# Retiming of the lead-in rounds before the recurrence: PE filler matmuls, V evacuation and the cell-state clear

A Trainium2 kernel in raw Bass, reviewed for correctness before it was run.

## The reference

~~~python
import numpy as np
import jax
import jax.numpy as jnp
def _softmax(x, axis=-1):
    return jax.nn.softmax(x, axis=axis)
def _gelu(x):
    return jax.nn.gelu(x, approximate=True)
def _silu(x):
    return jax.nn.silu(x)
def _sigmoid(x):
    return jax.nn.sigmoid(x)
def _layernorm(x, axis=-1, eps=1e-05):
    m = jnp.mean(x, axis=axis, keepdims=True)
    v = jnp.var(x, axis=axis, keepdims=True)
    return (x - m) / jnp.sqrt(v + eps)
def _scatter_add(tgt, idx, src, axis=0):
    return tgt.at[idx].add(src)
def _segment_sum(src, seg, n):
    return jax.ops.segment_sum(src, seg, n)
kernel_name = 'mk_conv_attn_hybrid_d2_conv_nhwc256_r4_432037'
def setup_inputs(seed: int=0):
    np.random.seed(seed)
    _w = jnp.asarray
    def _rec_inputs():
        import jax
        import jax.numpy as jnp
        _gk = jax.random.key(seed)
        x = -0.0002928 + 1 * jax.random.normal(jax.random.fold_in(_gk, 1), (4, 16, 16, 64), jnp.float32)
        return x
    x = _rec_inputs()
    def _L0_conv_setup():
        import jax, jax.numpy as jnp
        import numpy as np
        from jax import lax
        K_SIZE = 3
        STRIDE = 1
        PADDING = 1
        def _dcnv2(x, offset_w, offset_b, dcn_weight):
            k, stride, padding = (K_SIZE, STRIDE, PADDING)
            N, H, W, C = x.shape
            kk = k * k
            om = lax.conv_general_dilated(x, offset_w, window_strides=(stride, stride), padding='SAME', dimension_numbers=('NHWC', 'HWIO', 'NHWC')) + offset_b
            offset = om[..., :2 * kk]
            mask = jax.nn.sigmoid(om[..., 2 * kk:])
            oH = (H + 2 * padding - (k - 1)) // stride
            oW = (W + 2 * padding - (k - 1)) // stride
            pad_x = jnp.pad(x, ((0, 0), (padding, padding + 1), (padding, padding + 1), (0, 0)))
            base_y = jnp.arange(oH, dtype=x.dtype) * stride + padding
            base_x = jnp.arange(oW, dtype=x.dtype) * stride + padding
            kr = jnp.arange(k, dtype=x.dtype) - (k - 1) / 2.0
            inner_y = jnp.repeat(kr, k)
            inner_x = jnp.tile(kr, k)
            off_yx = offset.reshape(N, oH, oW, kk, 2)
            pos_y = base_y[None, :, None, None] + inner_y[None, None, None, :] + off_yx[..., 0]
            pos_x = base_x[None, None, :, None] + inner_x[None, None, None, :] + off_yx[..., 1]
            pos_y = jnp.clip(pos_y, 0.0, H + 2 * padding - 1.0)
            pos_x = jnp.clip(pos_x, 0.0, W + 2 * padding - 1.0)
            y1 = jnp.floor(pos_y)
            x1 = jnp.floor(pos_x)
            y1i = y1.astype(jnp.int32)
            x1i = x1.astype(jnp.int32)
            y2i = y1i + 1
            x2i = x1i + 1
            gather = jax.vmap(lambda px, yi, xi: px[yi, xi])
            v1 = gather(pad_x, y1i, x1i)
            v2 = gather(pad_x, y1i, x2i)
            v3 = gather(pad_x, y2i, x1i)
            v4 = gather(pad_x, y2i, x2i)
            lh = (pos_y - y1)[..., None]
            lw = (pos_x - x1)[..., None]
            hh = 1.0 - lh
            hw = 1.0 - lw
            value = (hh * hw * v1 + hh * lw * v2 + lh * hw * v3 + lh * lw * v4) * mask[..., None]
            value = jnp.transpose(value, (0, 1, 2, 4, 3)).reshape(N, oH, oW, C * kk)
            w = jnp.transpose(dcn_weight, (1, 2, 3, 0)).reshape(C * kk, -1)
            return jnp.einsum('nhwc,cf->nhwf', value, w)
        key = jax.random.key(seed)
        k1, k2, k3 = jax.random.split(key, 3)
        x = jax.random.normal(k1, (4, 16, 16, 64), dtype=jnp.float32)
        offset_w = jax.random.normal(k2, (3, 3, 64, 27), dtype=jnp.float32) * 0.01
        offset_b = jnp.zeros((1, 1, 1, 27), dtype=jnp.float32)
        dcn_weight = jax.random.normal(k3, (64, 64, 3, 3), dtype=jnp.float32) * 0.02
        return {'x': x, 'offset_w': offset_w, 'offset_b': offset_b, 'dcn_weight': dcn_weight}
    _L0_conv_all = _L0_conv_setup()
    _L0_conv_in = {k: v for k, v in _L0_conv_all.items() if k in ('offset_w', 'offset_b', 'dcn_weight')}
    del _L0_conv_all
    def _L1_attn_setup():
        import jax, jax.numpy as jnp
        import numpy as np
        H = 8
        HD = 32
        LN_EPS = 1e-05
        def _layernorm(x, g, b):
            m = jnp.mean(x, axis=-1, keepdims=True)
            v = jnp.mean(jnp.square(x - m), axis=-1, keepdims=True)
            return (x - m) * jax.lax.rsqrt(v + LN_EPS) * g + b
        key = jax.random.key(seed)
        ks = jax.random.split(key, 8)
        D, DFF = (64, 256)
        B, N = (8, 512)
        s = 0.02
        return {'x': jax.random.normal(ks[0], (B, N, D), jnp.float32), 'w_qkv': jax.random.normal(ks[1], (3 * H * HD, D), jnp.float32) * s, 'w_out': jax.random.normal(ks[2], (D, H * HD), jnp.float32) * s, 'b_out': jnp.zeros((D,), jnp.float32), 'w1': jax.random.normal(ks[3], (DFF, D), jnp.float32) * s, 'wv': jax.random.normal(ks[4], (DFF, D), jnp.float32) * s, 'w2': jax.random.normal(ks[5], (D, DFF), jnp.float32) * s, 'ln1_g': jnp.ones((D,), jnp.float32), 'ln1_b': jnp.zeros((D,), jnp.float32), 'ln2_g': jnp.ones((D,), jnp.float32), 'ln2_b': jnp.zeros((D,), jnp.float32)}
    _L1_attn_all = _L1_attn_setup()
    _L1_attn_in = {k: v for k, v in _L1_attn_all.items() if k in ('w_qkv', 'w_out', 'b_out', 'w1', 'wv', 'w2', 'ln1_g', 'ln1_b', 'ln2_g', 'ln2_b')}
    del _L1_attn_all
    def _L1_ffn_setup():
        import jax, jax.numpy as jnp
        import numpy as np
        from jax import lax
        key = jax.random.key(seed)
        B, T, I, H = (16, 512, 64, 64)
        ks = jax.random.split(key, 13)
        s = 1.0 / np.sqrt(H)
        def w(k, shape):
            return jax.random.uniform(k, shape, jnp.float32, -s, s)
        return {'x': jax.random.normal(ks[0], (B, T, I), jnp.float32), 'U_i': w(ks[1], (I, H)), 'V_i': w(ks[2], (H, H)), 'b_i': w(ks[3], (H,)), 'U_f': w(ks[4], (I, H)), 'V_f': w(ks[5], (H, H)), 'b_f': w(ks[6], (H,)), 'U_c': w(ks[7], (I, H)), 'V_c': w(ks[8], (H, H)), 'b_c': w(ks[9], (H,)), 'U_o': w(ks[10], (I, H)), 'V_o': w(ks[11], (H, H)), 'b_o': w(ks[12], (H,))}
    _L1_ffn_all = _L1_ffn_setup()
    _L1_ffn_in = {k: v for k, v in _L1_ffn_all.items() if k in ('U_i', 'V_i', 'b_i', 'U_f', 'V_f', 'b_f', 'U_c', 'V_c', 'b_c', 'U_o', 'V_o', 'b_o')}
    del _L1_ffn_all
    return {'x': x, 'L0_conv_offset_w': _L0_conv_in['offset_w'], 'L0_conv_offset_b': _L0_conv_in['offset_b'], 'L0_conv_dcn_weight': _L0_conv_in['dcn_weight'], 'L1_attn_w_qkv': _L1_attn_in['w_qkv'], 'L1_attn_w_out': _L1_attn_in['w_out'], 'L1_attn_b_out': _L1_attn_in['b_out'], 'L1_attn_w1': _L1_attn_in['w1'], 'L1_attn_wv': _L1_attn_in['wv'], 'L1_attn_w2': _L1_attn_in['w2'], 'L1_attn_ln1_g': _L1_attn_in['ln1_g'], 'L1_attn_ln1_b': _L1_attn_in['ln1_b'], 'L1_attn_ln2_g': _L1_attn_in['ln2_g'], 'L1_attn_ln2_b': _L1_attn_in['ln2_b'], 'L1_ffn_U_i': _L1_ffn_in['U_i'], 'L1_ffn_V_i': _L1_ffn_in['V_i'], 'L1_ffn_b_i': _L1_ffn_in['b_i'], 'L1_ffn_U_f': _L1_ffn_in['U_f'], 'L1_ffn_V_f': _L1_ffn_in['V_f'], 'L1_ffn_b_f': _L1_ffn_in['b_f'], 'L1_ffn_U_c': _L1_ffn_in['U_c'], 'L1_ffn_V_c': _L1_ffn_in['V_c'], 'L1_ffn_b_c': _L1_ffn_in['b_c'], 'L1_ffn_U_o': _L1_ffn_in['U_o'], 'L1_ffn_V_o': _L1_ffn_in['V_o'], 'L1_ffn_b_o': _L1_ffn_in['b_o']}
def reference(x, L0_conv_offset_w, L0_conv_offset_b, L0_conv_dcn_weight, L1_attn_w_qkv, L1_attn_w_out, L1_attn_b_out, L1_attn_w1, L1_attn_wv, L1_attn_w2, L1_attn_ln1_g, L1_attn_ln1_b, L1_attn_ln2_g, L1_attn_ln2_b, L1_ffn_U_i, L1_ffn_V_i, L1_ffn_b_i, L1_ffn_U_f, L1_ffn_V_f, L1_ffn_b_f, L1_ffn_U_c, L1_ffn_V_c, L1_ffn_b_c, L1_ffn_U_o, L1_ffn_V_o, L1_ffn_b_o):
    import jax
    import jax.numpy as jnp
    def _L0_conv_ref(x, offset_w, offset_b, dcn_weight):
        import jax, jax.numpy as jnp
        import numpy as np
        from jax import lax
        K_SIZE = 3
        STRIDE = 1
        PADDING = 1
        def _dcnv2(x, offset_w, offset_b, dcn_weight):
            k, stride, padding = (K_SIZE, STRIDE, PADDING)
            N, H, W, C = x.shape
            kk = k * k
            om = lax.conv_general_dilated(x, offset_w, window_strides=(stride, stride), padding='SAME', dimension_numbers=('NHWC', 'HWIO', 'NHWC')) + offset_b
            offset = om[..., :2 * kk]
            mask = jax.nn.sigmoid(om[..., 2 * kk:])
            oH = (H + 2 * padding - (k - 1)) // stride
            oW = (W + 2 * padding - (k - 1)) // stride
            pad_x = jnp.pad(x, ((0, 0), (padding, padding + 1), (padding, padding + 1), (0, 0)))
            base_y = jnp.arange(oH, dtype=x.dtype) * stride + padding
            base_x = jnp.arange(oW, dtype=x.dtype) * stride + padding
            kr = jnp.arange(k, dtype=x.dtype) - (k - 1) / 2.0
            inner_y = jnp.repeat(kr, k)
            inner_x = jnp.tile(kr, k)
            off_yx = offset.reshape(N, oH, oW, kk, 2)
            pos_y = base_y[None, :, None, None] + inner_y[None, None, None, :] + off_yx[..., 0]
            pos_x = base_x[None, None, :, None] + inner_x[None, None, None, :] + off_yx[..., 1]
            pos_y = jnp.clip(pos_y, 0.0, H + 2 * padding - 1.0)
            pos_x = jnp.clip(pos_x, 0.0, W + 2 * padding - 1.0)
            y1 = jnp.floor(pos_y)
            x1 = jnp.floor(pos_x)
            y1i = y1.astype(jnp.int32)
            x1i = x1.astype(jnp.int32)
            y2i = y1i + 1
            x2i = x1i + 1
            gather = jax.vmap(lambda px, yi, xi: px[yi, xi])
            v1 = gather(pad_x, y1i, x1i)
            v2 = gather(pad_x, y1i, x2i)
            v3 = gather(pad_x, y2i, x1i)
            v4 = gather(pad_x, y2i, x2i)
            lh = (pos_y - y1)[..., None]
            lw = (pos_x - x1)[..., None]
            hh = 1.0 - lh
            hw = 1.0 - lw
            value = (hh * hw * v1 + hh * lw * v2 + lh * hw * v3 + lh * lw * v4) * mask[..., None]
            value = jnp.transpose(value, (0, 1, 2, 4, 3)).reshape(N, oH, oW, C * kk)
            w = jnp.transpose(dcn_weight, (1, 2, 3, 0)).reshape(C * kk, -1)
            return jnp.einsum('nhwc,cf->nhwf', value, w)
        return _dcnv2(x, offset_w, offset_b, dcn_weight)
    def _L1_attn_ref(x, w_qkv, w_out, b_out, w1, wv, w2, ln1_g, ln1_b, ln2_g, ln2_b):
        import jax, jax.numpy as jnp
        import numpy as np
        H = 8
        HD = 32
        LN_EPS = 1e-05
        def _layernorm(x, g, b):
            m = jnp.mean(x, axis=-1, keepdims=True)
            v = jnp.mean(jnp.square(x - m), axis=-1, keepdims=True)
            return (x - m) * jax.lax.rsqrt(v + LN_EPS) * g + b
        B, N, D = x.shape
        scale = HD ** (-0.5)
        qkv = x @ w_qkv.T
        q, k, v = jnp.split(qkv, 3, axis=-1)
        def to_heads(t):
            return t.reshape(B, N, H, HD).transpose(0, 2, 1, 3)
        q, k, v = (to_heads(q), to_heads(k), to_heads(v))
        sim = jnp.einsum('bhid,bhjd->bhij', q, k) * scale
        attn = jax.nn.softmax(sim, axis=-1)
        o = jnp.einsum('bhij,bhjd->bhid', attn, v)
        o = o.transpose(0, 2, 1, 3).reshape(B, N, H * HD)
        y = o @ w_out.T + b_out
        x1 = _layernorm(y + x, ln1_g, ln1_b)
        ff = jax.nn.gelu(y @ w1.T, approximate=False) * (y @ wv.T)
        ff = ff @ w2.T
        return _layernorm(ff + x1, ln2_g, ln2_b)
    def _L1_ffn_ref(x, U_i, V_i, b_i, U_f, V_f, b_f, U_c, V_c, b_c, U_o, V_o, b_o):
        import jax, jax.numpy as jnp
        import numpy as np
        from jax import lax
        B, T, _ = x.shape
        H = U_i.shape[1]
        xt = jnp.swapaxes(x, 0, 1)
        xi = xt @ U_i + b_i
        xf = xt @ U_f + b_f
        xg = xt @ U_c + b_c
        xo = xt @ U_o + b_o
        h0 = jnp.zeros((B, H), x.dtype)
        c0 = jnp.zeros((B, H), x.dtype)
        def step(carry, xs):
            h, c = carry
            xi_t, xf_t, xg_t, xo_t = xs
            i_t = jax.nn.sigmoid(xi_t + h @ V_i)
            f_t = jax.nn.sigmoid(xf_t + h @ V_f)
            g_t = jnp.tanh(xg_t + h @ V_c)
            o_t = jax.nn.sigmoid(xo_t + h @ V_o)
            c_new = h * c + i_t * g_t
            h_new = o_t * jnp.tanh(c_new)
            return ((h_new, c_new), h_new)
        (_, _), hs = lax.scan(step, (h0, c0), (xi, xf, xg, xo))
        return jnp.swapaxes(hs, 0, 1)
    def _gn(v, G=32, eps=1e-05):
        B_, H_, W_, C_ = v.shape
        g = v.reshape(B_, H_, W_, G, C_ // G)
        m = jnp.mean(g, axis=(1, 2, 4), keepdims=True)
        s = jnp.var(g, axis=(1, 2, 4), keepdims=True)
        return ((g - m) / jnp.sqrt(s + eps)).reshape(v.shape)
    def _ln_c(v, eps=1e-06):
        m = jnp.mean(v, axis=-1, keepdims=True)
        s = jnp.var(v, axis=-1, keepdims=True)
        return (v - m) / jnp.sqrt(s + eps)
    def _ln_t(v, eps=1e-05):
        m = jnp.mean(v, axis=-1, keepdims=True)
        s = jnp.var(v, axis=-1, keepdims=True)
        return (v - m) / jnp.sqrt(s + eps)
    def _to_tokens(v):
        B_, H_, W_, C_ = v.shape
        return v.reshape(B_, H_ * W_, C_)
    def _from_tokens(t, like):
        return t.reshape(like.shape)
    x = x + _L0_conv_ref(_gn(x), L0_conv_offset_w, L0_conv_offset_b, L0_conv_dcn_weight)
    t = _to_tokens(x)
    t = t + _L1_attn_ref(_ln_t(t), L1_attn_w_qkv, L1_attn_w_out, L1_attn_b_out, L1_attn_w1, L1_attn_wv, L1_attn_w2, L1_attn_ln1_g, L1_attn_ln1_b, L1_attn_ln2_g, L1_attn_ln2_b)
    t = t + _L1_ffn_ref(_ln_t(t), L1_ffn_U_i, L1_ffn_V_i, L1_ffn_b_i, L1_ffn_U_f, L1_ffn_V_f, L1_ffn_b_f, L1_ffn_U_c, L1_ffn_V_c, L1_ffn_b_c, L1_ffn_U_o, L1_ffn_V_o, L1_ffn_b_o)
    x = _from_tokens(t, x)
    return x
_drawn_inputs = setup_inputs
def setup_inputs(seed=0):
    import zlib
    import numpy as np
    out = dict(_drawn_inputs(seed))
    spreads = {'L0_conv_offset_b': (0.0, 0.1),
     'L1_attn_b_out': (0.0, 0.1),
     'L1_attn_ln1_g': (1.0, 0.2),
     'L1_attn_ln1_b': (0.0, 0.1),
     'L1_attn_ln2_g': (1.0, 0.2),
     'L1_attn_ln2_b': (0.0, 0.1)}
    factors = {'L1_attn_w_qkv': 8.0,
     'L1_attn_w_out': 8.0,
     'L1_attn_w1': 8.0,
     'L1_attn_wv': 8.0,
     'L1_attn_w2': 8.0,
     'L1_ffn_U_i': 3.742,
     'L1_ffn_V_i': 8.0,
     'L1_ffn_b_i': 8.0,
     'L1_ffn_V_c': 7.553,
     'L1_ffn_b_c': 6.356,
     'L1_ffn_U_o': 3.56,
     'L1_ffn_V_o': 8.0,
     'L1_ffn_b_o': 8.0}
    for name, (base, spread) in spreads.items():
        noise = np.random.default_rng([zlib.crc32(name.encode()), seed]).standard_normal(out[name].shape)
        drawn = base * np.exp(spread * noise) if base else spread * noise
        out[name] = jnp.asarray(drawn.astype(out[name].dtype))
    for name, factor in factors.items():
        out[name] = (out[name] * factor).astype(out[name].dtype)
    return out
~~~

## The kernel before

This version passed the check below.

Parts that the change does not touch are left out, as marked.

~~~python
from contextlib import ExitStack
import numpy as np
import concourse.bass as bass
from concourse import mybir
F32 = mybir.dt.float32
BF16 = mybir.dt.bfloat16
ALU = mybir.AluOpType
ACT = mybir.ActivationFunctionType
AX = mybir.AxisListType
P = 128
B, SIDE, C = 4, 16, 64
N = SIDE * SIDE
TAPS = 9
OFFS = 3 * TAPS
HALVES = N // P
HEADS, HD = 8, 32
HG = HEADS * HD // P
HPG = HEADS // HG
DFF = 256
FT = DFF // P
TT = 32
NT = N // TT
STEPS = TT
HC = C // 2
CHUNK = 16
LEAD = 38
FIRST = -5
OUT_LAG = 2
GN_EPS = LN_EPS = 1e-5
COLS_LOAD = 5120
COLS_GROUPS = 4096
COLS_Z = 6144
COLS_HATS = 2048
COLS_LN = 11264
COLS_TURN = 256
COLS_TURNED = 2048
COLS_EARLY = 800
COLS_STEP = 1800
COLS_TABLE = 1500
K_ID, K_PAIR, K_MASK, K_BASE, K_GRID = 0, 128, 256, 260, 296
K_END = 312
CW_OW, CW_OB = 0, TAPS * 2 * OFFS
CW_END = CW_OB + 1
AW_QKV, AW_OUT, AW_W1, AW_WV = 0, 768, 768 + HG * C, 768 + HG * C + DFF
AW_W2 = AW_WV + DFF
AW_BO = AW_W2 + FT * C
AW_END = AW_BO + 1
LW_V, LW_U, LW_END = 0, 3 * C, 6 * C
VEC_BO, VEC_G1, VEC_B1, VEC_G2, VEC_B2 = range(5)
def hybrid_kernel(nc, x_fm2, x_fm, conv_w, dcn_w, attn_w, lstm_w, vecs, consts, out):
    ctx = ExitStack()
    with ctx:
        def sb(name, shape, dt=F32):
            return ctx.enter_context(nc.sbuf_tensor(name, shape, dt))
        def bank(name):
            return ctx.enter_context(nc.psum_tensor(name, [P, 512], F32))
        def sem(name):
            return ctx.enter_context(nc.semaphore(name))
        X2 = sb("X2", [P, 2, N])
        X = sb("X", [C, B, N])
        CW = sb("CW", [P, CW_END])
        DW = sb("DW", [P, 2, TAPS * C])
        AW = sb("AW", [P, AW_END])
        LW = sb("LW", [C + 1, LW_END])
        VEC = sb("VEC", [P, 5, C])
        K = sb("K", [P, K_END])
# ... lines 67 to 71 left out
        OW = CW[:, CW_OW:CW_OB].rearrange("p (t o) -> p t o", t=TAPS)
        OB = CW[0:2 * OFFS, CW_OB:CW_OB + 1]
# ... lines 74 to 79 left out
        XN = sb("XN", [P, 2, SIDE + 2, SIDE + 2])
        XC = sb("XC", [P, 2, N])
        OM = sb("OM", [2 * OFFS, 2, N])
        POS = sb("POS", [P, 2, B, TAPS, HALVES])
        MK = sb("MK", [P, B, TAPS, HALVES])
        HAT = sb("HAT", [P, 2, B, TAPS, HALVES, SIDE])
        A = sb("A", [P, 4, HALVES, N])
        AT = sb("AT", [P, 4, 2, HALVES, P])
        Z = sb("Z", [P, 2, B, TAPS, C])
# ... lines 89 to 93 left out
        Y = sb("Y", [P, NT, C])
        YB = sb("YB", [P, NT, C])
        TB = sb("TB", [P, NT, C])
        YF = sb("YF", [P, B, N])
        KF = sb("KF", [P, HG, B, N])
        V = sb("V", [P, B, HALVES, HEADS * HD])
        QB = sb("QB", [P, HG, B, HPG, TT])
# ... lines 101 to 103 left out
        E = sb("E", [P, 2, N])
        ET = sb("ET", [P, 2, HALVES, P])
        O = sb("O", [P, HG, B, TT])
        AY = sb("AY", [P, P])
# ... lines 108 to 110 left out
        GE = sb("GE", [P, FT, P])
        FF = sb("FF", [P, FT, P])
# ... lines 113 to 118 left out
        XT = sb("XT", [C + 1, NT, B, TT])
        VW = sb("VW", [P, 3, C])
        UW = sb("UW", [C + 1, 3, C])
        H = sb("H", [P, STEPS, B])
        HF = sb("HF", [C, B, TT])
        SA = sb("SA", [C, 2, B, 4])
        TO = sb("TO", [C, B])
        OUT = sb("OUT", [P, 2, C])
        scrap = sb("scrap", [1, 1])
        FB = sb("FB", [P, 512], BF16)
# ... lines 129 to 137 left out
        CS = b_o[C:P, 0:4 * B].rearrange("p (b q) -> p b q", q=4)
        TC = b_o[C:P, 4 * B:5 * B]
# ... lines 140 to 165 left out
        GROUPS = [(b, k) for b in range(B) for k in range(TAPS)]
        UNITS = [(hg, b) for hg in range(HG) for b in range(B)]
        NU = len(UNITS)
        LAST = NT * STEPS
        def start(m):
            return m * STEPS - LEAD
        def at(g):
            return [(m, g - start(m)) for m in range(NT) if FIRST <= g - start(m) < LEAD]
        def leaving(g):
            m, o = divmod(g - OUT_LAG, STEPS)
            return m - 1 if o == 0 and 1 <= m <= NT else None
        EVERY = range(start(0) + FIRST, LAST + OUT_LAG + 2)
        @block.sync
# ... lines 179 to 192 left out
        def _(pool):
# ... lines 194 to 227 left out
            for g in EVERY:
                for m, o in at(g):
                    if o in (24, 29, 32):
                        j = (24, 29, 32).index(o)
                        i = 3 * m + j + 1
                        pool.wait_ge(t_mv, i)
                        nc.gpsimd.tensor_scalar(rs[:, j, :], mv[:, j, 1:2], LN_EPS, None, ALU.add).then_inc(tp_link, 1)
                        pool.wait_ge(tp_link, i)
                        nc.gpsimd.tensor_tensor(rs[:, j, :], rs[:, j, :], half_neg[:, 0:1], ALU.pow).then_inc(t_rs, 1)
                if g > 0 and g % STEPS == 0 and g <= LAST:
                    m = g // STEPS - 1
                    if m >= 1:
# ... lines 240 to 245 left out
        def _(pe):
# ... lines 247 to 301 left out
            def gather(g):
                b, k = GROUPS[g]
                pe.wait_ge(at_sb, g + 1)
                if k == 0 and b >= 2:
                    pe.wait_ge(t0f_done, 2 * (b - 1))
                for pt in range(2):
# ... lines 308 to 363 left out
            def turn_probs(m, u):
                i = NU * m + u
                if u == 0:
                    pe.wait_ge(q_done, NU * (m + 1))
                elif i >= 1:
                    pe.wait_ge(et_sb, i)
                pe.wait_ge(e_norm, i + 1)
# ... lines 371 to 374 left out
            def weigh(m, u):
                hg, b = UNITS[u]
                i = NU * m + u
                pe.wait_ge(et_sb, i + 1)
                if i < B:
                    pe.wait_ge(v_sb, B)
                if u == 0 and m >= 1:
                    pe.wait_ge(o_done, NU * (m - 1) + HPG)
                if u == B and m >= 1:
                    pe.wait_ge(xt_done, m)
                if u == B and m >= 2:
                    pe.wait_ge(out_add, m - 1)
                for h in range(HALVES):
                    mm = nc.tensor.matmul(b_w[hg][:, P * b:P * (b + 1)], V[:, b, h, P * hg:P * (hg + 1)],
                                          ET[:, i % 2, h, :], start=(h == 0), stop=(h == HALVES - 1),
                                          skip_group_check=True)
                mm.then_inc(pv_mm, 1)
                return 4 * HALVES * P
            def project(m):
                pe.wait_ge(o_done, NU * (m + 1))
                for hg in range(HG):
                    nc.tensor.matmul(b_t[:, 0:C], O[:, hg, :, :].rearrange("p b t -> p (b t)"),
                                     AW[:, AW_OUT + C * hg:AW_OUT + C * (hg + 1)], start=(hg == 0), stop=(hg == HG - 1))
                for hg in range(HG):
                    mm = nc.tensor.matmul(b_t[0:C, P:2 * P], AW[:, AW_OUT + C * hg:AW_OUT + C * (hg + 1)],
                                          O[:, hg, :, :], start=(hg == 0), stop=(hg == HG - 1))
                mm.then_inc(y_mm, 1)
                return 4 * HG * 2 * P
            def widen(m):
                pe.wait_ge(ay_done, m + 1)
                pe.wait_ge(r_done, 2 * m + 1)
                for j in range(2 * FT):
                    mm = nc.tensor.matmul(b_t[:, P * j:P * (j + 1)], AW[:, AW_W1 + P * j:AW_W1 + P * (j + 1)],
                                          AY[:], start=True, stop=True)
                mm.then_inc(h_mm, 1)
                return 4 * 2 * FT * P
            def narrow(m):
                pe.wait_ge(ff_done, m + 1)
                for j in range(FT):
                    mm = nc.tensor.matmul(b_t[:, 0:C], FF[:, j, :], AW[:, AW_W2 + C * j:AW_W2 + C * (j + 1)],
                                          start=(j == 0), stop=(j == FT - 1))
                mm.then_inc(ff_mm, 1)
                return 4 * FT * P
            def turn_input(m):
                pe.wait_ge(ln3_done, m + 1)
                nc.tensor.transpose(b_t[0:C, 0:P], LN3[:], ident).then_inc(xt_mm, 1)
                return 2 * P
            def turn_states(m):
                pe.wait_ge(hf_done, 2 * (m + 1))
                pe.wait_ge(xt_done, min(m + 2, NT))
                nc.tensor.transpose(b_t[:, 0:C], HF[:].rearrange("p b s -> p (b s)"), ident[0:C, 0:C]).then_inc(out_mm, 1)
                return 2 * P
            def beside(g):
                cols = 0
                for m, o in at(g):
                    if o == FIRST:
                        cols += queries(m)
                    if m == 0 and o in (FIRST, FIRST + 1, 0, 1):
                        values((FIRST, FIRST + 1, 0, 1).index(o))
                    ahead = 2 if m == 0 else 0
                    if o + ahead in range(0, 2 * NU, 2):
                        cols += scores(m, (o + ahead) // 2)
                    if o in range(3, 3 + 2 * NU, 2):
                        cols += turn_probs(m, (o - 3) // 2)
                    if o in range(5, 5 + 2 * NU, 2):
                        cols += weigh(m, (o - 5) // 2)
                    if o == 22:
                        cols += project(m)
                    if o == 24:
                        cols += widen(m)
                    if o == 27:
                        cols += narrow(m)
                    if o == 34:
                        cols += turn_input(m)
                if leaving(g) is not None:
                    cols += turn_states(leaving(g))
                return cols
            def preload(s, gate, dst, width, off, first):
                m, c = divmod(s // CHUNK, STEPS // CHUNK)
                o = dst[0:C, 0:CHUNK * width].rearrange("p (s q) -> p s q", q=width)[:, :, off:off + B]
                r = XT[:, m, :, CHUNK * c:CHUNK * (c + 1)].rearrange("p b s -> p s b")
                nc.tensor.matmul(o, UW[:, gate, :], r, start=first, stop=True, skip_group_check=True)
            def preload_ig(s):
                if s >= 1:
                    pe.wait_ge(gates, s)
                pe.wait_ge(xt_done, s // STEPS + 1)
                preload(s, 0, b_ig, 2 * B, 0, True)
                preload(s, 1, b_ig, 2 * B, B, False)
            for g in EVERY:
                if g == 0:
                    pe.wait_ge(lw_done, 6)
                    pe.wait_ge(zeroed, 10)
                    preload_ig(0)
                if 0 <= g < LAST:
                    sc = g % CHUNK
                    if g >= 1:
                        pe.wait_ge(h_done, g)
                    for gate in range(2):
                        for r in (slice(0, HC), slice(HC, C)):
                            mm = nc.tensor.matmul(b_ig[r, 8 * sc + 4 * gate:8 * sc + 4 * gate + 4], VW[:, gate, r],
                                                  H[:, g % STEPS, :], start=False, stop=True, skip_group_check=True)
                    mm.then_inc(ig_mm, 1)
                    if sc == 0:
                        preload(g, 2, b_o, B, 0, True)
                    nc.tensor.matmul(b_o[0:C, 4 * sc:4 * sc + 4], VW[:, 2, :], H[:, g % STEPS, :], start=False,
                                     stop=True, skip_group_check=True).then_inc(o_mm, 1)
                cols = beside(g)
                if any(o in (0, 23) for _, o in at(g)):
                    cols -= COLS_TABLE
                if 0 <= g < LAST:
                    if (g + 1) % CHUNK == 0 and g + 1 < LAST:
                        fill(COLS_STEP // 3 - cols, b_fill)
                        preload_ig(g + 1)
                    else:
                        fill(COLS_STEP - cols, b_fill)
                elif g < 0:
                    fill(COLS_EARLY - cols, b_fill)
        @block.scalar
        def _(act):
            act.dma_start(K[:], consts).then_inc(ld_k, 16)
            act.dma_start(X[:], x_fm).then_inc(ld_x1, 16)
            act.dma_start(LW[:], lstm_w).then_inc(ld_lw, 16)
            act.wait_ge(gn_rs, 1)
            act.wait_ge(xn_done, 2)
            for j in range(2):
                nc.scalar.copy(XC[:, j, :].rearrange("p (y x) -> p y x", y=SIDE), XN[:, j, 1:SIDE + 1, 1:SIDE + 1]
                               ).then_inc(xc_done, 1)
            def z_out(i):
                b, pt = divmod(i, 2)
                for m in range(2):
                    act.wait_ge(z_mm, 2 * i + m + 1)
                    nc.scalar.copy(Z[:, pt, b, :, :].rearrange("p k f -> p (k f)")[:, 288 * m:288 * (m + 1)],
                                   b_z[2 * (i % 2) + m][:, 0:288]).then_inc(z_sb, 1)
            act.wait_ge(om_mm, 1)
            nc.scalar.activation(OM[:].rearrange("p j q -> p (j q)"), b_om[0:2 * OFFS, :], ACT.Identity, bias=OB
                                 ).then_inc(om_sb, 1)
            z_out(0)
            z_out(1)
            act.wait_ge(omt_done, 1)
            for i in range(4):
                j, h = divmod(i, 2)
                src = b_omt[:, 54 * i:54 * (i + 1)].rearrange("p (b o) -> p b o", b=2)[:, :, 18:27]
                nc.scalar.activation(MK[:, 2 * j:2 * j + 2, :, h], src, ACT.Tanh, scale=0.5).then_inc(mask_act, 1)
            for b in range(B):
                v = HAT[:, :, b, :, :, :].rearrange("p d k h v -> p d (k h v)")
                act.wait_ge(dist, b + 1)
                nc.scalar.activation(v, v, ACT.Abs).then_inc(hat_abs, 1)
                act.wait_ge(hat_abs, b + 1)
                nc.scalar.activation(v, v, ACT.Relu, bias=1.0, scale=-1.0).then_inc(hat_act, 1)
                if b < 3:
                    z_out(2 * b + 2)
                    z_out(2 * b + 3)
            for g in range(len(GROUPS)):
                act.wait_ge(at_mm, g + 1)
                if g >= 4:
                    act.wait_ge(cv_mm, g - 3)
                nc.scalar.copy(AT[:, g % 4, :, :, :].rearrange("p a h q -> p (a h q)"), b_at[g % 3][:]
                               ).then_inc(at_sb, 1)
            act.wait_ge(zeroed, 10)
            act.wait_ge(t0_mm, 1)
            nc.scalar.copy(T0[:].rearrange("p n c -> p (n c)"), b_misc[:]).then_inc(t0_sb, 1)
            for i in range(2):
                act.wait_ge(yt_mm, i + 1)
                nc.scalar.copy(YF[0:C, :, P * i:P * (i + 1)].rearrange("p b (n t) -> p n b t", n=4),
                               banks[1 + i][0:C, :].rearrange("p (n b t) -> p n b t", n=4, b=B)).then_inc(yf_done, 1)
            for i in range(4):
                hg, m = divmod(i, 2)
                act.wait_ge(k_mm, i + 1)
                nc.scalar.copy(KF[:, hg, 2 * m:2 * m + 2, :].rearrange("p b q -> p (b q)"), banks[3 + i][:]
                               ).then_inc(k_sb, 1)
            def blocks(m, hg, heads):
                act.wait_ge(q_mm, m + 1)
                if m >= 1:
                    act.wait_ge(s_mm, NU * m)
                for h in heads:
                    r = slice(HD * h, HD * (h + 1))
                    nc.scalar.mul(QB[r, hg, :, h, :], b_et[r, P * hg:P * (hg + 1)].rearrange("p (b t) -> p b t", b=B),
                                  HD ** -0.5).then_inc(q_done, 1)
            def exponents(m, u):
                i = NU * m + u
                act.wait_ge(s_max, i + 1)
                if i >= 2:
                    act.wait_ge(et_mm, i - 1)
                nc.scalar.activation(E[:, i % 2, :], b_s[i % 2][:, 0:N], ACT.Exp, bias=nmax[:, i % 2:i % 2 + 1],
                                     accum_out=rsum[:, i % 2:i % 2 + 1]).then_inc(e_done, 1)
            def turned(m, u):
                i = NU * m + u
                act.wait_ge(et_mm, i + 1)
                if i >= 2:
                    act.wait_ge(pv_mm, i - 1)
                nc.scalar.copy(ET[:, i % 2, :, :].rearrange("p h q -> p (h q)"), b_et[:, 0:N]).then_inc(et_sb, 1)
            def table_for(function):
                nc.scalar.activation(scrap[:], half_neg[0:1, 0:1], function)
            def gelu(m):
                act.wait_ge(h_mm, m + 1)
                nc.scalar.activation(GE[:].rearrange("p j q -> p (j q)"), b_t[:, 0:FT * P], ACT.Gelu).then_inc(ge_done, 1)
            act.wait_ge(zeroed, 10)
            for g in EVERY:
                if 0 <= g < LAST:
                    sc = g % CHUNK
                    act.wait_ge(ig_mm, g + 1)
                    nc.scalar.activation(SA[:, :, :, 2], b_ig[0:C, 8 * sc:8 * sc + 8].rearrange("p (g b) -> p g b", g=2),
                                         ACT.Tanh).then_inc(gates, 1)
                    act.wait_ge(o_mm, g + 1)
                    nc.scalar.activation(TO[:], b_o[0:C, 4 * sc:4 * sc + 4], ACT.Tanh).then_inc(o_gate, 1)
                    act.wait_ge(cell, g + 1)
                    nc.scalar.activation(TC, CS[:, :, 3], ACT.Tanh, scale=0.5).then_inc(tanh_c, 1)
                for m, o in at(g):
                    if o in range(-4, 0):
                        hg, part = divmod(o + 4, 2)
                        blocks(m, hg, range(2 * part, 2 * part + 2))
                    if o == 0:
                        table_for(ACT.Exp)
                    if o in range(1, 1 + 2 * NU, 2):
                        exponents(m, (o - 1) // 2)
                    if o in range(4, 4 + 2 * NU, 2):
                        turned(m, (o - 4) // 2)
                    if o == 23:
                        table_for(ACT.Gelu)
                    if o == 25:
                        gelu(m)
        @block.vector
        def _(dve):
            def link(ins, n=[0]):
                n[0] += 1
                ins.then_inc(v_link, 1)
                dve.wait_ge(v_link, n[0])
            nc.vector.memset(FB[:], 0.0).then_inc(fb_zero, 1)
            dve.wait_ge(ld_x, 16)
            for j in range(2):
                ins = nc.vector.bn_stats(gstat[:, j, :], X2[:, j, :])
            link(ins)
            for j in range(2):
                ins = nc.vector.bn_aggr(gmv[:, j, :], gstat[:, j, :])
            link(ins)
            nc.vector.tensor_copy(gme[:, :, 0:1], gmv[:, :, 0:1]).then_inc(gn_sent, 1)
            link(nc.vector.tensor_tensor(gsq[:], gmv[:, :, 0:1], gmv[:, :, 0:1], ALU.mult))
            nc.vector.tensor_tensor(gme[:, :, 1:2], gsq[:], gmv[:, :, 1:2], ALU.add).then_inc(gn_sent, 1)
            dve.wait_ge(gn_avg, 1)
            link(nc.vector.tensor_copy(gmv[:].rearrange("p j s -> p (j s)"), b_misc[:, 0:4]))
            link(nc.vector.tensor_tensor(gsq[:], gmv[:, :, 0:1], gmv[:, :, 0:1], ALU.mult))
            nc.vector.tensor_tensor(gvar[:], gmv[:, :, 1:2], gsq[:], ALU.subtract).then_inc(gn_var, 1)
            dve.wait_ge(zeroed, 10)
            dve.wait_ge(gn_rs, 1)
            for j in range(2):
                nc.vector.tensor_scalar(XN[:, j, 1:SIDE + 1, 1:SIDE + 1],
                                        X2[:, j, :].rearrange("p (y x) -> p y x", y=SIDE),
                                        gmv[:, j, 0:1], grs[:, j, :], ALU.subtract, ALU.mult).then_inc(xn_done, 1)
            dve.wait_ge(ld_k, 16)
            dve.wait_ge(omt_done, 1)
            dve.wait_ge(mask_act, 4)
            for i in range(4):
                j, h = divmod(i, 2)
                src = b_omt[:, 54 * i:54 * (i + 1)].rearrange("p (b o) -> p b o", b=2)[:, :, 0:18].rearrange(
                    "p b (k d) -> p b k d", d=2)
                for bb in range(2):
                    ins = nc.vector.tensor_tensor(POS[:, :, 2 * j + bb, :, h].rearrange("p d k -> p k d"),
                                                  src[:, bb], base[:, h], ALU.add)
            link(ins)
            pos = POS[:].rearrange("p d b k h -> p (d b k h)")
            nc.vector.tensor_scalar(MK[:], MK[:], 0.5, 0.5, ALU.mult, ALU.add)
            link(nc.vector.tensor_scalar(pos, pos, 0.0, float(SIDE + 1), ALU.max, ALU.min))
            for b in range(B):
                kh = TAPS * HALVES
                p_b = POS[:, :, b, :, :].rearrange("p d k h -> p d (k h)")
                nc.vector.tensor_tensor(HAT[:, :, b, :, :, :].rearrange("p d k h v -> p d (k h) v"),
                                        p_b[:, :, :, None].to_broadcast([P, 2, kh, SIDE]),
                                        grid[:, None, None, :].to_broadcast([P, 2, kh, SIDE]),
                                        ALU.subtract).then_inc(dist, 1)
            def masked(b):
                dve.wait_ge(hat_act, b + 1)
                v = HAT[:, 0, b, :, :, :].rearrange("p k h v -> p (k h) v")
                m = MK[:, b, :, :].rearrange("p k h -> p (k h)")
                link(nc.vector.tensor_tensor(v, v, m[:, :, None].to_broadcast([P, TAPS * HALVES, SIDE]), ALU.mult))
            def sampled(b):
                dve.wait_ge(cv_mm, TAPS * (b + 1))
                if b == 0:
                    dve.wait_ge(ld_x1, 16)
                low, high = (b_cv[b % 2][C * i:C * (i + 1), 0:N].rearrange("p (n t) -> p n t", t=TT) for i in range(2))
                nc.vector.tensor_tensor(T0F[:, :, b, :], low, X[:, b, :].rearrange("p (n t) -> p n t", t=TT), ALU.add
                                        ).then_inc(t0f_done, 1)
                dve.wait_ge(t0f_done, 2 * b + 1)
                nc.vector.tensor_tensor(T0F[:, :, b, :], high, T0F[:, :, b, :], ALU.add).then_inc(t0f_done, 1)
            for g, (b, k) in enumerate(GROUPS):
                if k == 0:
                    masked(b)
                if g >= 4:
                    dve.wait_ge(at_mm, g - 3)
                sh = [P, HALVES, SIDE, SIDE]
                nc.vector.tensor_tensor(A[:, g % 4, :, :].rearrange("p h (y x) -> p h y x", y=SIDE),
                                        HAT[:, 0, b, k, :, :, None].to_broadcast(sh),
                                        HAT[:, 1, b, k, :, None, :].to_broadcast(sh), ALU.mult).then_inc(a_done, 1)
                if k == 7 and b >= 1:
                    sampled(b - 1)
            sampled(B - 1)
            dve.wait_ge(t0_sb, 1)
            for n in range(NT):
                ins = nc.vector.bn_stats(st0[:, n, :], T0[:, n, :])
            link(ins)
            for n in range(NT):
                nc.vector.bn_aggr(mv0[:, n, :], st0[:, n, :]).then_inc(ln0_mv, 1)
            dve.wait_ge(ln0_rs, 1)
            for n in range(NT):
                nc.vector.tensor_scalar(Y[:, n, :], T0[:, n, :], mv0[:, n, 0:1], rs0[:, n, :], ALU.subtract,
                                        ALU.mult).then_inc(y_done, 1)
            dve.wait_ge(yb_done, 2)
            def values_out(b):
                dve.wait_ge(v_mm, b + 1)
                nc.vector.tensor_copy(V[:, b, :, :].rearrange("p h d -> p (h d)"), b_v[b][:]).then_inc(v_sb, 1)
            def largest(m, u):
                i = NU * m + u
                dve.wait_ge(s_mm, i + 1)
                nc.vector.tensor_reduce(nmax[:, i % 2:i % 2 + 1], b_s[i % 2][:, 0:N], AX.X, ALU.max, negate=True
                                        ).then_inc(s_max, 1)
            def inverse_sum(m, u):
                i = NU * m + u
                dve.wait_ge(e_done, i + 1)
                nc.vector.reciprocal(rinv[:, i % 2:i % 2 + 1], rsum[:, i % 2:i % 2 + 1]).then_inc(e_inv, 1)
            def normalised(m, u):
                i = NU * m + u
                dve.wait_ge(e_inv, i + 1)
                nc.vector.tensor_scalar(E[:, i % 2, :], E[:, i % 2, :], rinv[:, i % 2:i % 2 + 1], None, ALU.mult
                                        ).then_inc(e_norm, 1)
            def head_out(m, hg, h):
                dve.wait_ge(pv_mm, NU * m + B * (hg + 1))
                r = slice(HD * h, HD * (h + 1))
                nc.vector.tensor_copy(O[r, hg, :, :], b_w[hg][r, :].rearrange("p (b h t) -> p b h t", b=B, h=HPG)[:, :, h, :]
                                      ).then_inc(o_done, 1)
            def norm_stats(m, j, src):
                nc.vector.bn_stats(st[:, j, :], src).then_inc(st_done, 1)
            def norm_aggr(m, j):
                dve.wait_ge(st_done, 3 * m + j + 1)
                nc.vector.bn_aggr(mv[:, j, :], st[:, j, :]).then_inc(t_mv, 1)
            def norm_apply(m, j, dst, src):
                dve.wait_ge(t_rs, 3 * m + j + 1)
                return nc.vector.tensor_scalar(dst, src, mv[:, j, 0:1], rs[:, j, :], ALU.subtract, ALU.mult)
            def first(g):
                for m, o in at(g):
                    if m == 0 and o in (FIRST, FIRST + 1, 1, 2):
                        values_out((FIRST, FIRST + 1, 1, 2).index(o))
                    if m == 0 and o == 3:
                        nc.vector.memset(CS, 0.0).then_inc(cs_zero, 1)
                    if m == 0 and o in range(0, 2 * NU, 2):
                        largest(m, o // 2)
                    if m > 0 and o in range(1, 1 + 2 * NU, 2):
                        largest(m, (o - 1) // 2)
                    if o in range(2, 2 + 2 * NU, 2):
                        inverse_sum(m, (o - 2) // 2)
                    if o == 23:
                        dve.wait_ge(y_mm, m + 1)
                        nc.vector.tensor_scalar(AY[0:C, :], b_t[0:C, P:2 * P], AW[0:C, AW_BO:AW_BO + 1], None, ALU.add
                                                ).then_inc(ay_done, 1)
                    if o == 25:
                        norm_apply(m, 0, X1[:], R1[:]).then_inc(t_link, 1)
                    if o == 28:
                        dve.wait_ge(ff_mm, m + 1)
                        dve.wait_ge(t_link, 5 * m + 3)
                        nc.vector.tensor_tensor(R2[:], b_t[:, 0:C], X1[:], ALU.add).then_inc(r_done, 1)
                    if o == 30:
                        norm_apply(m, 1, R2[:], R2[:]).then_inc(t_link, 1)
                    if o == 31:
                        dve.wait_ge(t_link, 5 * m + 5)
                        nc.vector.tensor_tensor(T1[:, m, :], R2[:], TB[:, m, :], ALU.add).then_inc(t1_done, 1)
                    if o == 33:
                        norm_apply(m, 2, LN3[:], T1[:, m, :]).then_inc(ln3_done, 1)
                    if o == 36:
                        dve.wait_ge(xt_mm, m + 1)
                        nc.vector.tensor_copy(XT[0:C, m, :, :].rearrange("p b t -> p (b t)"), b_t[0:C, 0:P]
                                              ).then_inc(xt_done, 1)
                if leaving(g - 1) is not None:
                    m = leaving(g - 1)
                    dve.wait_ge(out_mm, m + 1)
                    if m >= 2:
                        dve.wait_ge(stored, 16 * B * (m - 1))
                    nc.vector.scalar_tensor_tensor(out=OUT[:, m % 2, :], in0=b_t[:, 0:C], scalar=0.5, in1=T1[:, m, :],
                                                   op0=ALU.mult, op1=ALU.add).then_inc(out_add, 1)
            def second(g):
                for m, o in at(g):
                    if o in range(2, 2 + 2 * NU, 2):
                        normalised(m, (o - 2) // 2)
                    if o == 20:
                        head_out(m, 1, 0)
                        head_out(m, 1, 1)
                    if o == 21:
                        head_out(m, 1, 3)
                    if o == 23:
                        nc.vector.tensor_tensor(R1[:], b_t[:, 0:C], YB[:, m, :], ALU.add).then_inc(r_done, 1)
                    if o == 24:
                        norm_aggr(m, 0)
                    if o == 29:
                        norm_aggr(m, 1)
                    if o == 32:
                        norm_aggr(m, 2)
            def third(g):
                for m, o in at(g):
                    if o == 26:
                        dve.wait_ge(ge_done, m + 1)
                        nc.vector.tensor_tensor(FF[:].rearrange("p j q -> p (j q)"), b_t[:, FT * P:2 * FT * P],
                                                GE[:].rearrange("p j q -> p (j q)"), ALU.mult).then_inc(ff_done, 1)
                    if o in range(12, 12 + HPG):
                        head_out(m, 0, o - 12)
                    if o == 20:
                        head_out(m, 1, 2)
                    if o == 23:
                        dve.wait_ge(r_done, 2 * m + 1)
                        norm_stats(m, 0, R1[:])
                    if o == 25:
                        dve.wait_ge(t_link, 5 * m + 1)
                        nc.vector.tensor_tensor(X1[:], X1[:], VEC[:, VEC_G1, :], ALU.mult).then_inc(t_link, 1)
                    if o == 26:
                        dve.wait_ge(t_link, 5 * m + 2)
                        nc.vector.tensor_tensor(X1[:], X1[:], VEC[:, VEC_B1, :], ALU.add).then_inc(t_link, 1)
                    if o == 28:
                        dve.wait_ge(r_done, 2 * m + 2)
                        norm_stats(m, 1, R2[:])
                    if o == 30:
                        dve.wait_ge(t_link, 5 * m + 4)
                        nc.vector.tensor_tensor(R2[:], R2[:], VEC[:, VEC_G2, :], ALU.mult).then_inc(t_link, 1)
                    if o == 31:
                        dve.wait_ge(t1_done, m + 1)
                        norm_stats(m, 2, T1[:, m, :])
            for g in EVERY:
                cell_step = 0 <= g < LAST
                first(g)
                if cell_step:
                    if g >= 1:
                        dve.wait_ge(h_done, g)
                    else:
                        dve.wait_ge(cs_zero, 1)
                    nc.vector.scalar_tensor_tensor(out=SA[:, 0, :, 3], in0=H[0:C, g % STEPS, :], scalar=0.5,
                                                   in1=CS[:, :, 3], op0=ALU.mult, op1=ALU.mult).then_inc(u_done, 1)
                second(g)
                if cell_step:
                    dve.wait_ge(gates, g + 1)
                    dve.wait_ge(u_done, g + 1)
                    nc.vector.tensor_tensor_scan(CS.rearrange("p b q -> p (b q)"),
                                                 SA[:, 0, :, :].rearrange("p b q -> p (b q)"),
                                                 SA[:, 1, :, :].rearrange("p b q -> p (b q)"), 0.0,
                                                 op0=ALU.add, op1=ALU.mult).then_inc(cell, 1)
                third(g)
                if cell_step:
                    dve.wait_ge(tanh_c, g + 1)
                    dve.wait_ge(o_gate, g + 1)
                    if g % STEPS == 0 and g >= STEPS:
                        dve.wait_ge(hf_done, 2 * (g // STEPS))
                    nc.vector.scalar_tensor_tensor(out=H[0:C, (g + 1) % STEPS, :], in0=TO[:], scalar=1.0, in1=TC,
                                                   op0=ALU.add, op1=ALU.mult).then_inc(h_done, 1)
def shape_constants():
    k = np.zeros((P, K_END), np.float32)
    p = np.arange(P)
    k[p, K_ID + p] = 1.0
    k[:, K_PAIR:K_PAIR + P] = np.where(p[:, None] // 2 == p[None, :] // 2, 0.5, 0.0)
    k[:, K_MASK:K_MASK + HPG] = np.where(p[:, None] // HD == np.arange(HPG)[None, :], HD ** -0.5, 0.0)
    base = np.zeros((P, HALVES, TAPS, 2), np.float32)
    for h in range(HALVES):
        for t in range(TAPS):
# ... lines 831 to 869 left out
def kernel(**inputs):
# ... lines 871 to 874 left out
    args = [nc.dram_tensor(f"in_{n}", a.shape, F32, kind="ExternalInput").ap() for n, a in arrays.items()]
    out = nc.dram_tensor("out_0_dram", (B, N, C), F32, kind="ExternalOutput").ap()
# ... lines 877 to 880 left out
~~~

## The change

The change trims the lead-in of the attention and LSTM pipeline. The tensor engine no longer issues filler matmuls in the first ten lead-in rounds; its `fill` calls start in the round where the first `weigh` runs. The vector engine copies the last two V banks out two rounds later, so that the first softmax maxima and sums are not queued behind those copies. The clear of the cell state moves one round later so that it still follows the last V copy.

~~~diff
--- before.py
+++ after.py
@@ -486,9 +486,9 @@
                         fill(COLS_STEP // 3 - cols, b_fill)
                         preload_ig(g + 1)
                     else:
                         fill(COLS_STEP - cols, b_fill)
-                elif g < 0:
+                elif start(0) + 5 <= g < 0:
                     fill(COLS_EARLY - cols, b_fill)
         @block.scalar
         def _(act):
             act.dma_start(K[:], consts).then_inc(ld_k, 16)
@@ -709,11 +709,11 @@
                 dve.wait_ge(t_rs, 3 * m + j + 1)
                 return nc.vector.tensor_scalar(dst, src, mv[:, j, 0:1], rs[:, j, :], ALU.subtract, ALU.mult)
             def first(g):
                 for m, o in at(g):
-                    if m == 0 and o in (FIRST, FIRST + 1, 1, 2):
-                        values_out((FIRST, FIRST + 1, 1, 2).index(o))
-                    if m == 0 and o == 3:
+                    if m == 0 and o in (FIRST, FIRST + 1, 3, 4):
+                        values_out((FIRST, FIRST + 1, 3, 4).index(o))
+                    if m == 0 and o == 4:
                         nc.vector.memset(CS, 0.0).then_inc(cs_zero, 1)
                     if m == 0 and o in range(0, 2 * NU, 2):
                         largest(m, o // 2)
                     if m > 0 and o in range(1, 1 + 2 * NU, 2):
~~~

## The check

The check is the build for the chip, then a run in the instruction-level simulator with its race detector on. The run must end, and the outputs must be finite and agree with the reference within bounds. The ways it can end:

A. it passes
B. a data race: two accesses to the same memory (SBUF, PSUM or DRAM) that nothing orders, a PSUM bank conflict among them
C. a semaphore race: a wait that different increments can meet, or an increment or clear that is not ordered with a wait and can change what the wait sees
D. deadlock or hang: instructions wait on each other for ever, whether the build finds the cycle, the simulator stops, or the run times out
E. NaN or inf turns up in an output or on the way
F. wrong values: finite, but they differ from the reference by more than the check allows
G. a read of memory that was never written or still holds another tile's data, or an access out of bounds
H. the build refuses the kernel: no space, an operand or instruction that the hardware rules do not allow, or a check of the builder such as low-precision accumulation
I. the chip stops the program with an error

## The review, before the run

`start(0)` is -38, so the lead-in runs from g = -43 (o = -5) to g = -1 (o = 37). Filler now runs only for g >= -33, that is o >= 5. On DVE, `values_out(2)` and `values_out(3)` move from o = 1, 2 to o = 3, 4. `memset(CS, 0.0)` moves from o = 3 to o = 4.

**V banks against later PE writes.** `values` still runs on PE at o = -5, -4, 0, 1, and each copy still waits `v_mm, b + 1`. The first reader of V is `weigh(0, 0)` at o = 5. It waits `if i < B: pe.wait_ge(v_sb, B)`, so all four copies are complete before V is read. PE order carries that wait to everything later: `b_w`, `b_t` at o = 22, and the gate banks at g = 0.

Between `values(3)` and that wait, PE writes only these:
- `scores` into `b_s` at o = 2 and 4;
- `turn_probs(0)` into `b_et` at o = 3;
- `turn_probs(1)` into `b_et` at o = 5.

The old order gave `turn_probs(0)` an accidental guarantee: `e_norm >= 1` came after both late copies. That guarantee is gone, and it would matter only if `b_v[2]` or `b_v[3]` were `b_et`. The definition of `b_v` is not shown. Eight banks fit as two `b_s`, one `b_et`, four V banks (two `b_w`, `b_ig`, `b_o`) and one bank for filler. `b_et` is also busy with queries in this window, so sharing is unlikely.

**Filler.** The old version filled right after `values(3)` at o = 1 with nothing between. Since it passed, `b_fill` cannot overlap a V bank. Removing filler takes away writes that nobody reads, and `fill` at o = 5 comes after the `v_sb` wait inside `beside(g)`.

**Deadlock.**
- DVE at o = 2 needs `s_mm` 2 (PE o = 0) and `e_done` 1 (ACT o = 1, which needs `s_max` 1 from DVE o = 0).
- DVE at o = 3 needs `v_mm` 3 (PE o = 0).
- DVE at o = 4 needs `v_mm` 4 (PE o = 1), `s_mm` 3 (PE o = 2) and `e_done` 2 (ACT o = 3, which needs `s_max` 2 from DVE o = 2).
- PE at o = 5 needs `e_norm` 2 and `v_sb` 4 (DVE o = 4) and `et_sb` 1 (ACT o = 4).

No DVE round up to 4 needs PE from o = 5 on, so there is no cycle. Even a hidden `values(3)` wait on `v_sb` 3 would be met: DVE reaches `values_out(2)` needing only PE work from o = 0.

**Counts.** The tuple `(FIRST, FIRST + 1, 3, 4)` still has four entries, so `v_sb` reaches 4, from one engine in order. `cs_zero` reaches 1 at g = -34 and is awaited at g = 0. No wait threshold changes.

**CS clear, the least trusted place.** `CS` lies in `b_o[C:P, 0:16]`, and `b_o` is probably one of the late V banks. The code order is right: `values_out(3)` comes before the `memset` within `first(4)`. Before, `normalised(0)` sat between them with its wait on `e_inv`, which ordered the two by semaphore. Now the copy and the clear are adjacent on DVE with no wait.

This is a write after a read on one in-order queue. The hazard the Trainium skill reports as measured (VectorE: DVE Perf Modes) is the opposite case, a read after a write. The copy reads columns 0 to 15 of those partitions among its first elements, and the clear follows it down the same pipeline. It fails only if the race detector demands a semaphore for same-engine write-after-read. The visible code has no unguarded example that settles this.

**Other users of `b_o`.** PE first writes `b_o[0:C]` at g = 0, after `v_sb` 4, in other quadrants than `CS`. ACT first writes `TC` at g = 0, after `cell`. Both are ordered.

**Numerics, shapes, build.** Operands, dtypes and arithmetic are unchanged. V is fully written before use, and `CS` is zeroed before the first `scalar_tensor_tensor`.

A 71%, B 20%, C 1%, D 3%, E 1%, F 2%, G 1%, H 1%, I 0%.

Forecast: A

## The result

The version failed with a data race.

~~~text
RaceCondition: Single-core race (core 0)
WRITE(bank1) without proper synchronization with prior op READ(bank1) which is DVE instruction #106, but this WRITE is only synchronized with DVE instructions through #104.
Prior Instruction I-6287 : DVE TensorCopy wait:S[v_mm]>=3 out=[dt.float32@V_set+1024:[[2048, 128], [1, 512]]] in=[dt.float32@bank1_set:[[512, 128], [1, 512]]]  update:S[v_sb]++1
Current Instruction I-6290 : DVE Memset out=[dt.float32@bank1_set+32768:[[512, 64], [1, 16]]] mode=Const constant=0  update:S[cs_zero]++1
~~~

## The repair

A later version passed the same check. Against the failing version:

~~~diff
--- before.py
+++ after.py
@@ -706,19 +706,20 @@
                 dve.wait_ge(st_done, 3 * m + j + 1)
                 nc.vector.bn_aggr(mv[:, j, :], st[:, j, :]).then_inc(t_mv, 1)
             def norm_apply(m, j, dst, src):
                 dve.wait_ge(t_rs, 3 * m + j + 1)
                 return nc.vector.tensor_scalar(dst, src, mv[:, j, 0:1], rs[:, j, :], ALU.subtract, ALU.mult)
             def first(g):
                 for m, o in at(g):
                     if m == 0 and o in (FIRST, FIRST + 1, 3, 4):
                         values_out((FIRST, FIRST + 1, 3, 4).index(o))
-                    if m == 0 and o == 4:
+                    if m == 0 and o == 6:
+                        dve.wait_ge(v_sb, B)
                         nc.vector.memset(CS, 0.0).then_inc(cs_zero, 1)
                     if m == 0 and o in range(0, 2 * NU, 2):
                         largest(m, o // 2)
                     if m > 0 and o in range(1, 1 + 2 * NU, 2):
                         largest(m, (o - 1) // 2)
                     if o in range(2, 2 + 2 * NU, 2):
                         inverse_sum(m, (o - 2) // 2)
                     if o == 23:
                         dve.wait_ge(y_mm, m + 1)
~~~

## Why

The clear of the cell state and the copy of a V bank touch the same PSUM bank, and after the change no wait orders the clear behind the copy; only their place in the DVE queue does.

**The two instructions.** The prior one waits `S[v_mm]>=3` and writes `V_set+1024`. One batch of V is 2 × 256 = 512 columns, so this is `values_out(2)`. It reads all 512 columns of bank1.

The memset writes bank1 at offset 32768 = 64 × 512, with 64 partitions and 16 columns. That is `CS = b_o[C:P, 0:4 * B]`. So `b_o` and `b_v[2]` are the same bank, and the overlap is partitions 64–127, columns 0–15.

**The order after the change.** For m = 0, DVE issues:

- o = 2: `largest(0, 1)`, `inverse_sum(0, 0)`, `normalised(0, 0)`
- o = 3: `values_out(2)`
- o = 4: `values_out(3)`, then the memset

No other m is active in these rounds. If the copy is #106, then `normalised(0, 0)` is #105 and `inverse_sum(0, 0)` is #104. `normalised` waits `dve.wait_ge(e_inv, i + 1)`, which proves that #104 has finished. That matches the message's "through #104".

The only wait after it is `v_mm`, which PE raises. At o = 0 and 1 the visible PE code has not yet waited on anything later from DVE. So the memset is unordered with #106.

**Why it passed before.** Both copies came earlier: `values_out(2)` at o = 1 and `values_out(3)` first in o = 2. `inverse_sum(0, 0)` followed them on DVE. The `e_inv` wait of `normalised(0, 0)` therefore covered both copies before the memset at o = 3. That softmax wait supplied the ordering, and no wait on the copies themselves did. The change moved the copies past it.

**The repair.** It has two parts:

- `dve.wait_ge(v_sb, B)` states the dependence. The four copies raise `v_sb` once each, so 4 means that all four have finished, `values_out(2)` included.
- Moving the memset from o = 4 to o = 6 places it behind `normalised(0, 1)` of round 4. That instruction waits for `e_inv` 2, and the `inverse_sum(0, 1)` that raises it comes after both copies.

By this reading either part alone would order the pair (each alone not run). The wait is the sturdier one, because it survives another retiming. Together they are a cure and do not merely silence the check: the write now really follows the end of the read. The later round probably keeps DVE from stalling on a copy that it has just issued.

`cs_zero` is still raised long before its wait at g = 0, since o = 6 is g = -32.

**Not involved.** The filler bound `start(0) + 5 <= g < 0` stays as it was in the passing repair. So does the tuple `(FIRST, FIRST + 1, 3, 4)`. The late copies are legal once the clear waits for them.

**Not settled.** The detector stopped at this pair. That nothing else was wrong rests on the repaired version passing with only these lines changed.

## On a chip

No harm on a chip is shown. The Trainium skill's page on VectorE perf modes measures stale same-engine reads after writes, which one intervening op removed; here it is a write after a read, with the 512-column `values_out(3)` between the two in one in-order queue. If the memset did overtake the read, part of batch 2's V would become zero, but no page or run shows that.

## The review in hindsight

The review found the place and the mechanism, but it chose A and left B at 20%. It wrote that `normalised(0)` "sat between them with its wait on `e_inv`, which ordered the two by semaphore", and that now the two run "with no wait". That is the fault.

The review named the right condition: "It fails only if the race detector demands a semaphore for same-engine write-after-read". What went wrong is the weight: the review gave that condition little and argued from the pipeline instead: "the clear follows it down the same pipeline". The check includes a race detector, so what counted was whether any wait covers the copy.

The review noted that "The visible code has no unguarded example that settles this" and read it as neutral. It pointed towards B. The printed DVE code puts a wait between its dependent steps: `link`, `u_done`, `t_link`, `e_inv`. The scan that overwrites `CS` also follows a `u_done` wait that covers the read of `CS` just before it. A passing kernel whose printed DVE code shows no unguarded conflict between two DVE instructions gives no ground for expecting the detector to allow one.

One small point: the conflicting copy is `values_out(2)`, one copy before the instruction adjacent to the memset. The binding of `b_v` is not printed, so that could not be read off.

## What to carry to other kernels

When instructions are moved between rounds, list for each pair on the same memory the wait that ordered it before, and check that this wait still lies between the two and that the increment it waits for still comes from the first, or, where the first is a compute instruction, from a later compute instruction of its engine, or from an instruction that had itself waited for one of these. The wait may belong to an unrelated chain, as the softmax `e_inv` wait did here. In this run the race detector did not accept program order on the Vector engine for a write after a read, even with another instruction in between. Where a buffer changes role, wait on the semaphore of each earlier access that may still be in flight, as `dve.wait_ge(v_sb, B)` does for the copies.
